# A change to a kernel

A Trainium2 kernel in Tile for eight cores. Each change is traced through the code before it is run; then its result is given, and at the end why.

## The inputs

From the reference program:

~~~python
kernel_name = 'mk_metaformer_d1_conv_nhwc768_r4_23c597'
~~~

The reference program's inputs, by name, type and shape, before any split over the cores:

~~~text
x: bfloat16 [2, 48, 48, 192]
L0_conv_registers: bfloat16 [16, 192]
L0_conv_qkv_w: bfloat16 [576, 192]
L0_conv_qkv_b: bfloat16 [576]
L0_conv_out_w: bfloat16 [192, 192]
L0_conv_out_b: bfloat16 [192]
L0_ffn_gate_w: bfloat16 [16, 192]
L0_ffn_w1: bfloat16 [16, 512, 192]
L0_ffn_w2: bfloat16 [16, 192, 512]
L0_ffn_w3: bfloat16 [16, 512, 192]
L0_ffn_sw1: bfloat16 [1024, 192]
L0_ffn_sw2: bfloat16 [192, 1024]
L0_ffn_sw3: bfloat16 [1024, 192]
~~~

## The kernel

This version passes the check below.

~~~python
import numpy as np
import ml_dtypes
import concourse.bass as bass
import concourse.tile as tile
from concourse import mybir
from concourse.kernels.custom_comms.mesh import tile_mesh_allgather_device
BF = mybir.dt.bfloat16
F16 = mybir.dt.float16
F32 = mybir.dt.float32
I32 = mybir.dt.int32
U32 = mybir.dt.uint32
U16 = mybir.dt.uint16
ACT = mybir.ActivationFunctionType
ALU = mybir.AluOpType
AX = mybir.AxisListType
PSUM = bass.MemoryType.PSUM
DRAM = bass.MemoryType.DRAM
CS = [0, 7, 14, 21, 28, 35, 41]
QR = [(0, 10), (4, 17), (11, 24), (18, 31), (25, 38), (32, 44), (38, 48)]
QOFF = [0, 120, 276, 432, 588, 744, 888]
NEG = -1.0e30
GC = [0, 10, 20, 30, 38, 48]
TS = [120, 120, 120, 96, 120]
TB = [0, 120, 240, 360, 456, 576]
CAP = 128
def input_shard_spec():
    return {}
def _consts():
    b = np.zeros((32, 1008), np.float32)
    for t in range(7):
        q0, q1 = QR[t]
        nq = q1 - q0
        blk = np.zeros((32, 12, nq), np.float32)
        for r in range(12):
            blk[r, r, :] = 1.0
        for i in range(7):
            kc = CS[t] + i
            for q in range(q0, q1):
                s = min(max(q - 3, 0), 41)
                ok = s <= kc <= s + 6 and not (t == 5 and kc == 41)
                blk[12 + i, :, q - q0] = 0.0 if ok else NEG
        b[:, QOFF[t]:QOFF[t] + 12 * nq] = blk.reshape(32, -1)
    mb = np.tile(b, (4, 1))
    mk = np.zeros((8, 32, 18, 7), np.float32)
    for p in range(8):
        for r in range(12):
            fq = 12 * p + r
            img, pos = divmod(fq, 48)
            s = min(max(pos - 3, 0), 41)
            for f in range(18):
                fk = 12 * p - 3 + f
                ok = 0 <= fk < 96 and fk // 48 == img and s <= fk % 48 <= s + 6
                mk[p, r, f, :] = 0.0 if ok else NEG
        for i in range(7):
            mk[p, 12 + i, :, i] = 1.0
        mk[p, 19] = 1.0
    mk = np.tile(mk.reshape(8, 32, 126), (1, 4, 1)).reshape(8 * 128, 126)
    ident = np.eye(128, dtype=np.float32)
    ir = np.zeros((128, 2, 192), np.float32)
    ir[:, 0, 0:128] = np.eye(128)
    for p in range(64, 128):
        ir[p, 1, 64 + p] = 1.0
    tri = np.triu(np.ones((128, 128), np.float32), 1)
    ones = np.ones((128, 128), np.float32)
    row = np.arange(128)
    cm = np.zeros((128, 4, 32), np.float32)
    cmk = np.zeros((128, 4, 16), np.float32)
    for j in range(4):
        cm[(row // 16) % 4 == j, j, :] = 1.0
        cmk[row // 32 == j, j, :] = 1.0
    cst = np.concatenate([ident, ir.reshape(128, 384), tri, ones, cm.reshape(128, 128), cmk.reshape(128, 64)], 1)
    bf = lambda a: np.ascontiguousarray(a).astype(ml_dtypes.bfloat16)
    return bf(mb), bf(mk), bf(cst)
def kernel(tc, ins, outs):
    nc = tc.nc
    v, s, g, pe, sp = nc.vector, nc.scalar, nc.gpsimd, nc.tensor, nc.sync
    x = ins["x"].rearrange("b h w d -> (b h w) d")
    qkv_w, qkv_b = ins["L0_conv_qkv_w"], ins["L0_conv_qkv_b"]
    regs, out_w, out_b = ins["L0_conv_registers"], ins["L0_conv_out_w"], ins["L0_conv_out_b"]
    gate_w = ins["L0_ffn_gate_w"]
    w1 = ins["L0_ffn_w1"].rearrange("e i d -> (e i) d")
    w3 = ins["L0_ffn_w3"].rearrange("e i d -> (e i) d")
    w2 = ins["L0_ffn_w2"].rearrange("e d i -> (e d) i")
    sw1, sw3, sw2 = ins["L0_ffn_sw1"], ins["L0_ffn_sw3"], ins["L0_ffn_sw2"]
    out = outs[0].rearrange("b h w d -> (b h w) d")
    mb_np, mk_np, cst_np = _consts()
    mb_d, mk_d, cst_d = (nc.inline_tensor(mb_np, name="c_mb"), nc.inline_tensor(mk_np, name="c_mk"),
                         nc.inline_tensor(cst_np, name="c_cst"))
    from contextlib import ExitStack
    with ExitStack() as es:
        W = es.enter_context(tc.sbuf_pool(name="wts", bufs=1))
        D = es.enter_context(tc.tile_pool(name="dr", bufs=1, space=DRAM))
        R = es.enter_context(tc.sbuf_pool(name="rot", bufs=2))
        P = es.enter_context(tc.tile_pool(name="ps", bufs=1, space=PSUM))
        ea = es.enter_context(ExitStack())
        A = ea.enter_context(tc.sbuf_pool(name="att", bufs=1, reuse_waits="tile"))
        pid = nc.partition_id()
        top = (12 * pid - 3 * ((pid + 7) >> 3)) * 48
        bot = (12 * pid + 12 - 3 * ((pid + 1) >> 3)) * 48
        top = top.with_bounds(min_val=0, max_val=4608 - 144)
        bot = bot.with_bounds(min_val=0, max_val=4608 - 144)
        own = pid * 576
        NB = {"s": 4, "m": 1, "o": 3}
        def ps(name, tag, dt=F32, n=512):
            return P.tile([128, n], dt, name=name, tag=tag, bufs=NB[tag])
        PEO = mybir.EngineType.PE
        es.enter_context(tc.manual_schedule(engines={mybir.EngineType.SP}))
        man = es.enter_context(ExitStack())
        man.enter_context(tc.manual_schedule(engines={PEO}))
        s.preload_act_table_set("natural_log_exp_and_others")
        xh = A.tile([108, 8, 192], BF, name="xh")
        s.dma_start(out=xh[18:90], in_=x[bass.ds(own, 576), :].rearrange("(p t) d -> p t d", t=8))
        def tr(dst, src):
            o = dst if len(dst.shape) == 3 else dst.rearrange("p (a f) -> p a f", a=1)
            sp.dma_start_transpose(out=o, in_=src)
        wq = A.tile([128, 2, 576], BF, name="wq")
        sp.dma_start(out=xh[0:18], in_=x[bass.ds(top, 144), :].rearrange("(p t) d -> p t d", t=8))
        sp.dma_start(out=xh[90:108], in_=x[bass.ds(bot, 144), :].rearrange("(p t) d -> p t d", t=8))
        tr(wq[:, 0, :], qkv_w[:, 0:128])
        tr(wq[:, 1, :], qkv_w[:, 64:192])
        cst = W.tile([128, 960], BF, name="cst")
        ident = cst[:, 0:128]
        ires = cst[:, 128:512].rearrange("p (a d) -> p a d", a=2)
        tri = cst[:, 512:640]
        ones = cst[:, 640:768]
        cm = cst[:, 768:896].rearrange("p (j e) -> p j e", j=4)
        cmk = cst[:, 896:960].rearrange("p (j e) -> p j e", j=4)
        g.dma_start(out=wq[96:97, 0, :], in_=qkv_b.rearrange("(a n) -> a n", a=1))
        g.dma_start(out=cst[:], in_=cst_d[:, :])
        mk = A.tile([128, 126], BF, name="mk")
        g.dma_start(out=mk[:], in_=mk_d[bass.ds(pid * 128, 128), :])
        mb = A.tile([128, 1008], BF, name="mb")
        g.dma_start(out=mb[:], in_=mb_d[:, :])
        rg = A.tile([128, 2, 16], BF, name="rg")
        tr(rg[:, 0, :], regs[:, 0:128])
        tr(rg[:, 1, :], regs[:, 64:192])
        gw = W.tile([128, 2, 16], BF, name="gw")
        xr = A.tile([128, 2, 576], BF, name="xr")
        wo = A.tile([96, 2, 192], BF, name="wo")
        s.dma_start(out=wo[:], in_=out_w.rearrange("(a p) d -> p a d", a=2))
        tr(xr[:, 0, :], x[bass.ds(own, 576), 0:128])
        tr(xr[:, 1, :], x[bass.ds(own, 576), 64:192])
        tr(gw[:, 0, :], gate_w[:, 0:128])
        tr(gw[:, 1, :], gate_w[:, 64:192])
        sw1t = W.tile([128, 2, 1024], BF, name="sw1t")
        sw3t = W.tile([128, 2, 1024], BF, name="sw3t")
        sw2t = W.tile([128, 8, 192], BF, name="sw2t")
        for a, c0 in ((0, 0), (1, 64)):
            tr(sw1t[:, a, :], sw1[:, c0:c0 + 128])
            tr(sw3t[:, a, :], sw3[:, c0:c0 + 128])
        tr(sw2t[:], sw2[:, :])
        w1t, w3t, w2t = [], [], []
        def ld_w(c):
            t1 = W.tile([128, 2, 2048], BF, name=f"w1t{c}")
            t3 = W.tile([128, 2, 2048], BF, name=f"w3t{c}")
            t2 = W.tile([128, 4, 768], BF, name=f"w2t{c}")
            for a, c0 in ((0, 0), (1, 64)):
                tr(t1[:, a, :], w1[c * 2048:(c + 1) * 2048, c0:c0 + 128])
                tr(t3[:, a, :], w3[c * 2048:(c + 1) * 2048, c0:c0 + 128])
            tr(t2[:], w2[c * 768:(c + 1) * 768, :])
            w1t.append(t1)
            w3t.append(t3)
            w2t.append(t2)
        ld_w(0)
        ld_w(1)
        ld_w(2)
        eps1 = W.tile([128, 2], F32, name="eps1")
        v.memset(eps1[:, 0:1], 1e-6)
        v.memset(eps1[:, 1:2], 1e-5)
        mhalf = W.tile([128, 1], F32, name="mhalf")
        v.memset(mhalf[:], -0.5)
        xn = A.tile([108, 8, 320], BF, name="xn")
        xnv = xn[:].rearrange("p t (a w) -> p t a w", a=2)
        v.memset(xn[:, :, 96:160], 0.0)
        v.memset(xn[:, :, 96:97], 1.0)
        wqk = A.tile([128, 2, 24, 32], BF, name="wqk")
        g.memset(wqk[:], 0.0)
        vv = A.tile([126, 7, 12, 32], BF, name="vv")
        g.memset(vv[:, :, :, 16:32], 1.0)
        kreg = A.tile([128, 4, 128], BF, name="kreg")
        g.memset(kreg[:], 0.0)
        vreg = A.tile([128, 3, 128], BF, name="vreg")
        g.memset(vreg[:], 0.0)
        rgp = A.tile([128, 2, 8, 16], BF, name="rgp")
        g.memset(rgp[:], 0.0)
        mt = [A.tile([128, 384], BF, name=f"mt{i}") for i in range(2)]
        for m_ in mt:
            g.memset(m_[:], 1.0)
        wop = A.tile([96, 2, 12, 32], BF, name="wop")
        g.memset(wop[:], 0.0)
        xn2 = W.tile([128, 5, 320], BF, name="xn2")
        xn2v = xn2[:].rearrange("p t (a w) -> p t a w", a=2)
        g.memset(xn2[:, :, 96:160], 0.0)
        io16 = W.tile([128, 16], F32, name="io16")
        g.iota(io16[:], pattern=[[1, 16]], base=0, channel_multiplier=0, allow_small_or_imprecise_dtypes=True)
        slid = W.tile([128, 16], F32, name="slid")
        g.iota(slid[:], pattern=[[128, 16]], base=0, channel_multiplier=1, allow_small_or_imprecise_dtypes=True)
        iob = W.tile([1, 16], BF, name="iob")
        g.iota(iob[:], pattern=[[128, 16]], base=0, channel_multiplier=0, allow_small_or_imprecise_dtypes=True)
        lim = W.tile([128, 16], F32, name="lim")
        g.iota(lim[:], pattern=[[128, 16]], base=128, channel_multiplier=0, allow_small_or_imprecise_dtypes=True)
        iot = W.tile([128, 576], F16, name="iot")
        g.iota(iot[:], pattern=[[1, 576]], base=0, channel_multiplier=0, allow_small_or_imprecise_dtypes=True)
        meta = xn2[:, :, 256:264].bitcast(F32)
        for i in range(5):
            g.iota(meta[:, i, 0:1], pattern=[[0, 1]], base=TB[i], channel_multiplier=1, allow_small_or_imprecise_dtypes=True)
        zt = A.tile([128, 2112], BF, name="zt")
        g.memset(zt[:], 0.0)
        xs = D.tile([2048, 264], U16, name="xs")
        st = A.tile([108, 8, 6], F32, name="st")
        mv = A.tile([108, 8, 2], F32, name="mv")
        rs = A.tile([108, 8], F32, name="rs")
        for t in range(8):
            v.bn_stats(out=st[:, t, :], in_=xh[:, t, :])
        for t in range(8):
            v.bn_aggr(out=mv[:, t, :], in_=st[:, t, :])
        s.activation(out=rs[:], in_=mv[:, :, 1], func=ACT.Ln, bias=eps1[0:108, 0:1])
        s.activation(out=rs[:], in_=rs[:], func=ACT.Exp, scale=-0.5)
        nb = A.tile([108, 8], F32, name="nb")
        v.scalar_tensor_tensor(out=nb[:], in0=mv[:, :, 0], scalar=-1.0, in1=rs[:], op0=ALU.mult, op1=ALU.mult)
        for t in range(8):
            o, i = xnv[:, t, :, 0:96], xh[:, t, :].rearrange("p (a d) -> p a d", a=2)
            if t in (5, 6, 7):
                s.activation(out=o, in_=i, func=ACT.Identity, scale=rs[:, t:t + 1], bias=nb[:, t:t + 1])
            else:
                v.tensor_scalar(out=o, in0=i, scalar1=mv[:, t, 0:1], scalar2=rs[:, t:t + 1], op0=ALU.subtract, op1=ALU.mult)
        wz = A.tile([128, 512], BF, name="wz")
        v.memset(wz[:], 0.0)
        def warm(n):
            pw = ps("pw", "m")
            for _ in range(n):
                pe.matmul(pw[:], lhsT=wz[:, 0:128], rhs=wz[:], start=True, stop=True, skip_group_check=True)
        warm(27)
        v.tensor_copy(wqk[32:64, 1, :, 0:16], wq[32:64, 1, 0:384].rearrange("p (h e) -> p h e", e=16))
        v.tensor_copy(wqk[64:128, 1, :, 0:16], wq[64:128, 1, 0:384].rearrange("p (h e) -> p h e", e=16))
        v.tensor_copy(wqk[0:97, 0, :, 0:16], wq[0:97, 0, 0:384].rearrange("p (h e) -> p h e", e=16))
        xf = A.tile([128, 2, 864], BF, name="xf")
        xk = A.tile([128, 2, 7, 126], BF, name="xk")
        pts = [ps(f"xt{a}", "s", BF, 1024) for a in range(2)]
        for t in range(8):
            for a in range(2):
                pe.transpose(pts[a][:, t * 108:(t + 1) * 108], xn[:, t, a * 128:(a + 1) * 128] if a == 0 else xn[:, t, 128:256],
                             ident[0:108, 0:108])
        warm(10)
        for a in range(2):
            o = xf[:, a, :].rearrange("p (q t) -> p q t", t=8)
            i = pts[a][:, 0:864].rearrange("p (t q) -> p q t", t=8)
            (v.tensor_copy if a == 0 else s.copy)(o, i)
        for a in range(2):
            f = xf[:, a, :].rearrange("p (f c) -> p f c", c=48)
            eng = (v, s)[a]
            cp = v.tensor_copy
            v.tensor_copy(xk[:, a, 0:6, :].rearrange("p t (f c) -> p t f c", c=7), f[:, :, 0:42].rearrange("p f (t c) -> p t f c", c=7))
            cp(xk[:, a, 6, :].rearrange("p (f c) -> p f c", c=7), f[:, :, 41:48])
        qT = A.tile([128, 3, 576], BF, name="qT")
        kT = A.tile([128, 3, 7, 126], BF, name="kT")
        ne = 0
        def ev(o, i):
            nonlocal ne
            ne += 1
            (v.tensor_copy if ne % 2 or ne > 10 else s.copy)(o, i)
        def wl(a, h0):
            return wqk[:, a, h0:h0 + 4, :].rearrange("p h e -> p (h e)")
        def do_q(gg, h):
            pq = ps("pq", "o")
            for a in range(2):
                pe.matmul(pq[:, 0:288], lhsT=wl(a, gg * 4), rhs=xf[:, a, 144 + h * 288:144 + h * 288 + 288],
                          start=(a == 0), stop=(a == 1))
            ev(qT[:, gg, h * 288:(h + 1) * 288], pq[:, 0:288])
        def do_k(gg, t0, t1):
            pk = ps("pk", "o")
            n = (t1 - t0) * 126
            for a in range(2):
                pe.matmul(pk[:, 0:n], lhsT=wl(a, 12 + gg * 4), rhs=xk[:, a, t0:t1, :].rearrange("p t n -> p (t n)"),
                          start=(a == 0), stop=(a == 1))
            ev(kT[:, gg, t0:t1, :].rearrange("p t n -> p (t n)"), pk[:, 0:n])
        def do_v(t):
            pv = ps("pv", "o")
            for a in range(2):
                pe.matmul(pv[0:126, 0:192], lhsT=xk[:, a, t, :], rhs=wq[:, a, 384:576], start=(a == 0), stop=(a == 1))
            v.tensor_copy(vv[:, t, :, 0:16], pv[0:126, 0:192].rearrange("p (h e) -> p h e", e=16))
        preg = A.tile([128, 2, 576], BF, name="preg")
        g.memset(preg[64:128, 1, :], 0.0)
        def do_kreg():
            v.memset(rg[96:97, 0, :], 1.0)
            pr = ps("pr", "m")
            for gg in range(3):
                for a in range(2):
                    pe.matmul(pr[:, gg * 16:gg * 16 + 16], lhsT=wl(a, 12 + gg * 4), rhs=rg[:, a, :],
                              start=(a == 0), stop=(a == 1))
            kv = kreg[:].rearrange("p a b -> p (a b)")
            for gg in range(3):
                v.tensor_tensor(out=kv[:, gg * 192:gg * 192 + 64].rearrange("p (j r) -> p j r", j=4),
                                in0=pr[:, gg * 16:gg * 16 + 16].unsqueeze(1).broadcast_to([128, 4, 16]), in1=cmk, op=ALU.mult)
        def do_vreg():
            for lo, hi, a in ((0, 97, 0), (32, 64, 1), (64, 128, 1)):
                g.tensor_copy(rgp[lo:hi, a, :, :], rg[lo:hi, a, :].unsqueeze(1).broadcast_to([hi - lo, 8, 16]))
            pr2 = ps("pr2", "m")
            for a in range(2):
                pe.matmul(pr2[:, 0:192], lhsT=rgp[:, a, :, :].rearrange("p j r -> p (j r)"), rhs=wq[:, a, 384:576],
                          start=(a == 0), stop=(a == 1))
            for gg in range(3):
                q = slice(64, 128) if gg == 1 else slice(0, 64)
                o = vreg[q, gg, :].rearrange("p (j e) -> p j e", j=4)
                v.tensor_tensor(out=o[:, :, 0:16], in0=pr2[q, gg * 64:gg * 64 + 64].rearrange("p (j e) -> p j e", j=4),
                                in1=cm[q, :, 0:16], op=ALU.mult)
                g.tensor_copy(o[:, :, 16:32], cm[q, :, 16:32])
        def do_sreg(pr_, h):
            p2 = ps("p2", "o")
            m = 128 if pr_ == 0 else 64
            ks = (0, 1) if pr_ == 0 else (3,)
            for sl_ in ks:
                gg = 2 if sl_ == 3 else sl_
                pe.matmul(p2[0:m, 0:288], lhsT=kreg[:, sl_, 0:m], rhs=qT[:, gg, h * 288:(h + 1) * 288],
                          start=(sl_ == ks[0]), stop=(sl_ == ks[-1]))
            s.activation(out=preg[0:m, pr_, h * 288:(h + 1) * 288], in_=p2[0:m, 0:288], func=ACT.Exp, scale=0.25)
        woT = W.tile([128, 3, 192], BF, name="woT")
        def do_wo():
            g.tensor_copy(wop[:, :, :, 0:16], wo[:].rearrange("p a (h e) -> p a h e", e=16))
            po = ps("po", "m", BF, 1024)
            for gg in range(3):
                for a in range(2):
                    pe.transpose(po[:, gg * 192 + a * 96:gg * 192 + a * 96 + 96],
                                 wop[:, a, gg * 4:gg * 4 + 4, :].rearrange("p h e -> p (h e)"), ident[0:96, 0:96])
            v.tensor_copy(woT[:].rearrange("p g d -> p (g d)"), po[:, 0:576])
            g.dma_start(out=woT[16:17, 0, :], in_=out_b.rearrange("(a n) -> a n", a=1))
        oT = [W.tile([128, 384], BF, name=f"oT{a}") for a in range(5)]
        rr = W.tile([128, 5, 12], F32, name="rr")
        obank, closed = {}, {}
        def after(b, a):
            tc.add_manual_dep(b.ins, a.ins.name,
                              mybir.DependencyInfo(mybir.DependencyClass.NoSync, mybir.DependencyReason.DATA),
                              reason="order")
        qv = qT[:].rearrange("p g (r c) -> p g r c", c=48)
        prv = preg[:].rearrange("p g (r c) -> p g r c", c=48)
        shuf = [16 + i % 16 for i in range(32)]
        def open_q(a):
            ob = ps("ob", "o")
            obank[a] = ob
            w, n = GC[a + 1] - GC[a], TS[a]
            for gg in range(3):
                pe.matmul(ob[:, gg * n:(gg + 1) * n].rearrange("p (r c) -> p r c", c=w), lhsT=vreg[:, gg, :],
                          rhs=prv[:, gg // 2, :, GC[a]:GC[a + 1]], start=(gg == 0), stop=False, skip_group_check=True)
            if 3 * n % 32:
                pe.matmul(ob[:, 3 * n:3 * n + 24], lhsT=vreg[:, 0, :], rhs=preg[:, 0, 0:24], start=False, stop=False,
                          skip_group_check=True)
        def close_q(a):
            ob = obank[a]
            nb = (3 * TS[a] + 31) // 32
            n = nb * 32
            b3 = lambda t_: t_.rearrange("p (b r) -> p b r", r=32)
            d = R.tile([128, 384], F32, name="d", tag="d")
            v.transpose(out=d[:, 0:n], in_=ob[:, 0:n])
            v.reciprocal(rr[:, a, 0:nb], b3(d[:, 0:n])[:, :, 16])
            m_ = mt[a % 2]
            v.tensor_tensor(out=b3(m_[:, 0:n])[:, :, 0:16], in0=b3(d[:, 0:n])[:, :, 0:16],
                            in1=rr[:, a, 0:nb].unsqueeze(2).broadcast_to([128, nb, 16]), op=ALU.mult)
            closed[a] = v.transpose(out=oT[a][:, 0:n], in_=m_[:, 0:n])
        pbuf, lastexp = {}, {}
        def scores(t, pair):
            q0, q1 = QR[t]
            nq = q1 - q0
            n = 12 * nq
            js = (0, 1) if pair == 0 else (2, 3)
            sb = {j: ps("sc", "s") for j in js}
            for j in js:
                sl = slice(32 * j, 32 * j + 32)
                pe.matmul(sb[j][0:126, 0:3 * n].rearrange("p (g n) -> p g n", g=3), lhsT=mk[sl, :],
                          rhs=mb[sl, QOFF[t]:QOFF[t] + n].unsqueeze(1).broadcast_to([32, 3, n]), start=True, stop=False,
                          skip_group_check=True, tile_position=(32 * j, 0))
            for gg in range(3):
                for j in js:
                    sl = slice(32 * j, 32 * j + 32)
                    pe.matmul(sb[j][0:126, gg * n:(gg + 1) * n].rearrange("p (r c) -> p r c", c=nq),
                              lhsT=kT[sl, gg, t, :], rhs=qv[sl, gg, :, q0:q1], start=False, stop=(gg == 2),
                              skip_group_check=True, tile_position=(32 * j, 0))
            for j in js:
                p = R.tile([126, 468], BF, name="p", tag="p", bufs=10)
                lastexp[0] = s.activation(out=p[:, 0:3 * n], in_=sb[j][0:126, 0:3 * n], func=ACT.Exp, scale=0.25)
                pbuf[t, j] = p
        last = {0: 1, 1: 3, 2: 4, 3: 5, 4: 6}
        def av(t):
            q0, q1 = QR[t]
            nq = q1 - q0
            n = 12 * nq
            ov = [(a, max(q0, GC[a]), min(q1, GC[a + 1])) for a in range(5)]
            ov = [(a, c0, c1) for a, c0, c1 in ov if c0 < c1]
            for a, c0, c1 in ov:
                if a not in obank:
                    open_q(a)
            for a, c0, c1 in ov:
                w, m = GC[a + 1] - GC[a], TS[a]
                for gg in range(3):
                    for j in range(4):
                        pe.matmul(obank[a][32 * j:32 * j + 32, gg * m:(gg + 1) * m]
                                  .rearrange("p (r c) -> p r c", c=w)[:, :, c0 - GC[a]:c1 - GC[a]],
                                  lhsT=vv[:, t, gg * 4 + j, :],
                                  rhs=pbuf[t, j][:, gg * n:(gg + 1) * n].rearrange("p (r c) -> p r c", c=nq)[:, :, c0 - q0:c1 - q0],
                                  start=False, stop=False, skip_group_check=True, tile_position=(0, 32 * j))
            for a in range(5):
                if last[a] == t:
                    close_q(a)
        xrq = W.tile([128, 2, 576], BF, name="xrq")
        def do_xrq():
            for a in range(2):
                for q in range(5):
                    g.tensor_copy(xrq[:, a, TB[q]:TB[q + 1]].rearrange("p (r c) -> p r c", r=12),
                                  xr[:, a, :].rearrange("p (r c) -> p r c", c=48)[:, :, GC[q]:GC[q + 1]])
        xrf = xrq
        ts = [W.tile([128, 192], F32, name=f"ts{i}") for i in range(5)]
        xT2 = W.tile([128, 2, 576], BF, name="xT2")
        sel = [W.tile([128, 16], BF, name=f"sel{i}") for i in range(5)]
        scs = []
        pows, later = {}, []
        slots = xn2[:, :, 262:266].bitcast(F32)
        def post(i, late):
            k = TS[i]
            bank = ps("post", "m" if i < 2 else "o")
            rt = lambda nm, shp, dt=F32: W.tile(shp, dt, name=f"{nm}{i}")
            pp = bank
            for gg in range(3):
                pe.matmul(pp[0:k, 0:192], lhsT=oT[i][:, gg * k:(gg + 1) * k], rhs=woT[:, gg, :], start=(gg == 0), stop=False)
            for a in range(2):
                pe.matmul(pp[0:k, 0:192], lhsT=xrf[:, a, TB[i]:TB[i + 1]], rhs=ires[:, a, :], start=False, stop=(a == 1))
            st2, mv2, rs2 = rt("st2", [128, 6]), rt("mv2", [128, 2]), rt("rs2", [128, 1])
            v.bn_stats(out=st2[0:k], in_=pp[0:k, 0:192])
            v.bn_aggr(out=mv2[0:k], in_=st2[0:k])
            v.tensor_scalar(out=rs2[0:k], in0=mv2[0:k, 1:2], scalar1=1e-5, scalar2=None, op0=ALU.add)
            pows[i] = g.tensor_tensor(out=rs2[0:k], in0=rs2[0:k], in1=mhalf[0:k], op=ALU.pow)
            (s.copy if late else v.tensor_copy)(ts[i][0:k], pp[0:k, 0:192])
            v.tensor_scalar(out=xn2v[0:k, i, :, 0:96], in0=ts[i][0:k].rearrange("p (a d) -> p a d", a=2),
                            scalar1=mv2[0:k, 0:1], scalar2=rs2[0:k], op0=ALU.subtract, op1=ALU.mult)
            yield
            px = bank[:].bitcast(BF)[:, 384:640]
            for a in range(2):
                pe.transpose(px[:, a * 128:a * 128 + k], xn2[0:k, i, a * 128:a * 128 + 128], ident[0:k, 0:k])
            (s.copy if late else v.tensor_copy)(xT2[:, :, TB[i]:TB[i + 1]], px.rearrange("p (a n) -> p a n", a=2)[:, :, 0:k])
            yield
            pg = bank[:, 320:336]
            for a in range(2):
                pe.matmul(pg[0:k, 0:16], lhsT=xT2[:, a, TB[i]:TB[i + 1]], rhs=gw[:, a, :], start=(a == 0), stop=(a == 1))
            m8, i8 = rt("m8", [128, 8]), rt("i8", [128, 8], U32)
            s12 = rt("s12", [128, 2, 16], BF)
            nm, ex = rt("nm", [128, 1]), rt("ex", [128, 17])
            lg = pg[0:k, 0:16]
            v.max(out=m8[0:k], in_=lg)
            v.max_index(out=i8[0:k], in_max=m8[0:k], in_values=lg)
            v.tensor_tensor(out=s12[0:k], in0=io16[0:k].unsqueeze(1).broadcast_to([k, 2, 16]),
                            in1=i8[0:k, 0:2].unsqueeze(2).broadcast_to([k, 2, 16]), op=ALU.is_equal)
            v.tensor_tensor(out=sel[i][0:k], in0=s12[0:k, 0, :], in1=s12[0:k, 1, :], op=ALU.add)
            v.tensor_scalar(out=nm[0:k], in0=m8[0:k, 0:1], scalar1=(-0.5 if late else -1.0), scalar2=None, op0=ALU.mult)
            sm, r2 = meta[0:k, i, 1:2], meta[0:k, i, 2:3]
            if late:
                after(s.activation(out=ex[0:k, 0:16], in_=lg, func=ACT.Tanh, scale=0.5, bias=nm[0:k]), lastexp[0])
                after(s.activation(out=ex[0:k, 16:17], in_=m8[0:k, 1:2], func=ACT.Tanh, scale=0.5, bias=nm[0:k]), lastexp[0])
            else:
                s.activation(out=ex[0:k, 0:16], in_=lg, func=ACT.Exp, bias=nm[0:k], accum_out=sm)
                lastexp[1] = s.activation(out=ex[0:k, 16:17], in_=m8[0:k, 1:2], func=ACT.Exp, bias=nm[0:k])
            yield
            prk = bank[:, 336:352]
            pe.matmul(prk[0:k, 0:16], lhsT=ones[0:1, 0:k], rhs=iob[:], start=True, stop=False)
            for i2 in range(i):
                pe.matmul(prk[0:k, 0:16], lhsT=ones[0:TS[i2], 0:k], rhs=sel[i2][0:TS[i2]], start=False, stop=False)
            pe.matmul(prk[0:k, 0:16], lhsT=tri[0:k, 0:k], rhs=sel[i][0:k], start=False, stop=True)
            ov, rk, sli, jk = rt("ov", [128, 16]), rt("rk", [128, 16]), rt("sli", [128, 2], I32), rt("jk", [128, 16])
            v.tensor_tensor(out=ov[0:k], in0=prk[0:k, 0:16], in1=lim[0:k], op=ALU.is_ge)
            v.scalar_tensor_tensor(out=rk[0:k], in0=ov[0:k], scalar=65536.0, in1=prk[0:k, 0:16], op0=ALU.mult, op1=ALU.add)
            for h in range(2):
                v.scalar_tensor_tensor(out=jk[0:k], in0=s12[0:k, h, :], scalar=1.0, in1=rk[0:k], op0=ALU.mult, op1=ALU.mult,
                                       accum_out=slots[0:k, i, h:h + 1])
            v.tensor_copy(sli[0:k], slots[0:k, i, :])
            if late:
                v.tensor_scalar(out=ex[0:k], in0=ex[0:k], scalar1=-1.0, scalar2=1.0, op0=ALU.mult, op1=ALU.add)
                v.reciprocal(ex[0:k, 0:16], ex[0:k, 0:16])
                v.reciprocal(r2, ex[0:k, 16:17])
                v.tensor_reduce(out=sm, in_=ex[0:k, 0:16], axis=AX.X, op=ALU.add)
            else:
                v.tensor_scalar(out=sm, in0=sm, scalar1=0.5, scalar2=8.0, op0=ALU.mult, op1=ALU.add)
                v.tensor_scalar(out=r2, in0=ex[0:k, 16:17], scalar1=0.5, scalar2=0.5, op0=ALU.mult, op1=ALU.add)
            for h in range(2):
                sc = g.indirect_dma_start(out=xs[:], out_offset=bass.IndirectOffsetOnAxis(ap=sli[0:k, h:h + 1], axis=0),
                                          in_=xn2[0:k, i, 0:264].bitcast(U16), in_offset=None, bounds_check=2047, oob_is_err=False)
                later.append((i, sc))
                for o in scs:
                    tc.declare_no_dep(sc.ins, o.ins, reason="distinct rows")
                scs.append(sc)
            yield
        active = []
        def slot():
            for p in list(active):
                try:
                    next(p)
                except StopIteration:
                    active.remove(p)
        for gg in range(3):
            for h in range(2):
                do_q(gg, h)
        for gg in range(3):
            do_k(gg, 0, 4)
        scores(0, 0)
        do_kreg()
        scores(0, 1)
        do_v(0)
        do_v(1)
        for gg in range(3):
            do_k(gg, 4, 7)
        scores(1, 0)
        do_vreg()
        for h in range(2):
            do_sreg(0, h)
        do_v(2)
        for h in range(2):
            do_sreg(1, h)
        scores(1, 1)
        do_wo()
        do_xrq()
        g.dma_start(out=xs[0:1024, :].rearrange("(p t) c -> p (t c)", t=8), in_=zt[:].bitcast(U16))
        g.dma_start(out=xs[1024:2048, :].rearrange("(p t) c -> p (t c)", t=8), in_=zt[:].bitcast(U16))
        po_ = [post(i, i > 0) for i in range(5)]
        nx = lambda i: next(po_[i], None)
        slotA = {5: (0,), 6: (1,)}
        slotB = {3: (0,), 4: (0,), 5: (0, 1), 6: (2, 1)}
        for t in range(1, 7):
            if t > 1:
                scores(t, 0)
                if t == 2:
                    av(0)
                for i in slotA.get(t, ()):
                    nx(i)
                if t < 6:
                    do_v(t + 1)
                scores(t, 1)
                av(t - 1)
            for i in slotB.get(t, ()):
                nx(i)
        av(6)
        ea.close()
        B = es.enter_context(tc.sbuf_pool(name="moe", bufs=1, reuse_waits="tile"))
        hs = B.tile([128, 8, 576], BF, name="hs")
        acc = None
        def silu_mult(bank, n, o):
            sg = R.tile([128, 240], BF, name="sg", tag="sg", bufs=3)
            after(s.activation(out=sg[:, 0:n], in_=bank[:, 0:n], func=ACT.Silu), lastexp[0])
            i0, i1 = bank[:, n:2 * n], sg[:, 0:n]
            if len(o.shape) == 3:
                i0, i1 = (t_.rearrange("p (b c) -> p b c", b=2) for t_ in (i0, i1))
            v.tensor_tensor(out=o, in0=i0, in1=i1, op=ALU.mult)
        def shared(ibs, c):
            n = c.stop - c.start
            bank = ps("sh", "s")
            first = True
            for wi, w_ in enumerate((sw1t, sw3t)):
                for bi, ib in enumerate(ibs):
                    o0 = (wi * len(ibs) + bi) * n
                    for a in range(2):
                        pe.matmul(bank[:, o0:o0 + n], lhsT=w_[:, a, ib * 128:ib * 128 + 128], rhs=xT2[:, a, c],
                                  start=first, stop=(a == 1), skip_group_check=True)
                        first = False
            if len(ibs) == 1:
                silu_mult(bank, n, hs[:, ibs[0], c])
            else:
                silu_mult(bank, 2 * n, hs[:, ibs[0]:ibs[0] + 2, c])
        acc = [None] * 3
        def aslot(i, k):
            return acc[i // 2][0:k, (i % 2) * 192:(i % 2) * 192 + 192]
        def zdown(i):
            k = TS[i]
            if i % 2 == 0:
                acc[i // 2] = ps("acc", "o")
            for ib in range(8):
                pe.matmul(aslot(i, k), lhsT=hs[:, ib, TB[i]:TB[i + 1]], rhs=sw2t[:, ib, :],
                          start=(ib == 0 and i % 2 == 0), stop=False, skip_group_check=True)
        c0, c1_ = slice(0, 240), slice(240, 456)
        seq = [0, 1, "1", "2", 2, 3, "3", "1", "2", 4, 5, "4", "3", "2", 6, "3", "4", 7, "4", "3", "4", "1"]
        for u in seq:
            if isinstance(u, str):
                nx(int(u))
            else:
                shared((u,), c0)
        for p_ in po_:
            for _ in p_:
                pass
        zdown(0)
        zdown(1)
        for ib in range(8):
            shared((ib,), c1_)
        zdown(2)
        zdown(3)
        for ib in range(0, 8, 2):
            shared((ib, ib + 1), slice(456, 576))
        zdown(4)
        for i, sc in later:
            after(sc, pows[{0: 1, 1: 3}.get(i, 4)])
        tb = B.tile([128, 16, 4], F32, name="tb")
        rd = []
        xe = []
        for c in range(4):
            xc = B.tile([128, 2, 512], BF, name=f"xe{c}")
            xe.append(xc)
            for a in range(2):
                rd.append(sp.dma_start_transpose(out=xc[:, a, :].bitcast(U16).rearrange("p (a f) -> p a f", a=1),
                                                 in_=xs[c * 512:c * 512 + 512, a * 128:a * 128 + 128]))
            if c == 0:
                rd.append(s.dma_start(out=tb[:].bitcast(U16), in_=xs[:, 256:264].rearrange("(e p) c -> p e c", p=128)))
        ld_w(3)
        for r_ in rd:
            for sc in scs:
                tc.add_manual_dep(r_.ins, sc.ins.name,
                                  mybir.DependencyInfo(mybir.DependencyClass.Sync, mybir.DependencyReason.DATA),
                                  reason="scatter rows")
        wsl = W.tile([128, 16], F32, name="wsl")
        t1_ = W.tile([128, 16], F32, name="t1_")
        t2_ = W.tile([128, 16], F32, name="t2_")
        v.tensor_scalar(out=t1_[:], in0=tb[:, :, 1], scalar1=2.0, scalar2=-16.0, op0=ALU.mult, op1=ALU.add)
        v.reciprocal(t1_[:], t1_[:])
        v.tensor_scalar(out=t2_[:], in0=tb[:, :, 2], scalar1=2.0, scalar2=-2.0, op0=ALU.mult, op1=ALU.add)
        v.tensor_tensor(out=wsl[:], in0=tb[:, :, 3], in1=slid[:], op=ALU.not_equal)
        v.tensor_tensor(out=wsl[:], in0=wsl[:], in1=t2_[:], op=ALU.mult)
        v.scalar_tensor_tensor(out=wsl[:], in0=wsl[:], scalar=1.0, in1=t1_[:], op0=ALU.add, op1=ALU.mult)
        ys, hts = [], []
        def comb(ex):
            C = R.tile([128, 576], BF, name="C", tag="C", bufs=3)
            v.tensor_scalar(out=C[:], in0=iot[:], scalar1=tb[:, ex, 0:1], scalar2=wsl[:, ex:ex + 1],
                            op0=ALU.is_equal, op1=ALU.mult)
            for i in range(5):
                k = TS[i]
                pe.matmul(aslot(i, k), lhsT=C[:, TB[i]:TB[i + 1]], rhs=ys[ex][:], start=False, stop=(ex == 15),
                          skip_group_check=True)
        def down(ex):
            c, el = divmod(ex, 4)
            py = ps("py", "m")
            for ib in range(4):
                pe.matmul(py[:, 0:192], lhsT=hts[ex][:, ib * 128:ib * 128 + 128], rhs=w2t[c][:, ib, el * 192:el * 192 + 192],
                          start=(ib == 0), stop=(ib == 3))
            y = R.tile([128, 192], BF, name="y", tag="y", bufs=3)
            s.copy(y[:], py[:, 0:192])
            ys.append(y)
        for ex in range(16):
            c, el = divmod(ex, 4)
            p1 = ps("pe1", "s")
            p3 = ps("pe3", "s")
            for (pt_, wt) in ((p1, w1t[c]), (p3, w3t[c])):
                for ib in range(4):
                    o0 = el * 512 + ib * 128
                    for a in range(2):
                        pe.matmul(pt_[:, ib * 128:ib * 128 + 128], lhsT=wt[:, a, o0:o0 + 128],
                                  rhs=xe[c][:, a, el * 128:el * 128 + 128], start=(a == 0), stop=(a == 1))
            sg = R.tile([128, 512], BF, name="sge", tag="sge")
            s.activation(out=sg[:], in_=p1[:], func=ACT.Silu)
            ht = R.tile([128, 512], BF, name="ht", tag="ht")
            v.tensor_tensor(out=ht[:], in0=p3[:], in1=sg[:], op=ALU.mult)
            hts.append(ht)
            if ex >= 1:
                down(ex - 1)
            if ex >= 2:
                comb(ex - 2)
        down(15)
        comb(14)
        comb(15)
        every = B.tile([96, 48, 192], BF, name="every")
        grp = [list(range(8))]
        res = []
        for i in range(5):
            k = TS[i]
            r_ = W.tile([k, 192], BF, name=f"res{i}")
            v.tensor_tensor(out=r_[:], in0=aslot(i, k), in1=ts[i][0:k], op=ALU.add)
            res.append(r_)
        ov_ = out.rearrange("(n w) d -> n w d", w=48)
        with tc.collective(replica_groups=grp, shared_outs=[every[:]], sems=6) as cc:
            for i in range(5):
                cs = slice(GC[i], GC[i + 1])
                inc = cc.remote_dma_broadcast_einops(
                    every[:, cs, :], res[i][:].rearrange_multi_partition("(r w) d -> r w d", r=12),
                    remote_sem=cc.sems[i], local_sem=cc.sems[5], repeat="R r w d -> S (R r) w d")
                cc.wait_inc(cc.sems[i], inc, acquire=[every[:, cs, :]])
            cc.wait_inc(cc.sems[5], 5 * nc.gpsimd.remote_dma_broadcast_local_sem_inc,
                        acquire_for_writing=[r_[:] for r_ in res], block_collective=True)
        for i in range(5):
            (sp, s)[i % 2].dma_start(out=ov_[:, GC[i]:GC[i + 1], :], in_=every[:, GC[i]:GC[i + 1], :])
~~~

## The check

Each version is built for the chip and then run in the instruction-level simulator with its race detector on. The run must end, and the outputs must be finite and agree with the reference within bounds. A version can fail by a data race, a semaphore race, a deadlock, NaN or inf, wrong values, a read of memory that it has not written, or a refusal by the build. The simulator fills memory that was never written with NaN and refuses most reads of bytes that still belong to an earlier tile. Tile gives a tile its slot at its first write; tiles of one tag take their slots in the order in which the code first writes them, while other ready work may be reordered; a deadlock over slots is found when the kernel is built.

## Change 1, to the kernel above

~~~diff
--- before.py
+++ after.py
@@ -107,7 +107,7 @@
         es.enter_context(tc.manual_schedule(engines={mybir.EngineType.SP}))
         man = es.enter_context(ExitStack())
         man.enter_context(tc.manual_schedule(engines={PEO}))
-        s.preload_act_table_set("natural_log_exp_and_others")
+        s.preload_act_table_set("exp_and_others")
         xh = A.tile([108, 8, 192], BF, name="xh")
         s.dma_start(out=xh[18:90], in_=x[bass.ds(own, 576), :].rearrange("(p t) d -> p t d", t=8))
         def tr(dst, src):
@@ -164,9 +164,6 @@
         ld_w(0)
         ld_w(1)
         ld_w(2)
-        eps1 = W.tile([128, 2], F32, name="eps1")
-        v.memset(eps1[:, 0:1], 1e-6)
-        v.memset(eps1[:, 1:2], 1e-5)
         mhalf = W.tile([128, 1], F32, name="mhalf")
         v.memset(mhalf[:], -0.5)
         xn = A.tile([108, 8, 320], BF, name="xn")
@@ -176,18 +173,19 @@
         wqk = A.tile([128, 2, 24, 32], BF, name="wqk")
         g.memset(wqk[:], 0.0)
         vv = A.tile([126, 7, 12, 32], BF, name="vv")
-        g.memset(vv[:, :, :, 16:32], 1.0)
         kreg = A.tile([128, 4, 128], BF, name="kreg")
         g.memset(kreg[:], 0.0)
         vreg = A.tile([128, 3, 128], BF, name="vreg")
         g.memset(vreg[:], 0.0)
         rgp = A.tile([128, 2, 8, 16], BF, name="rgp")
         g.memset(rgp[:], 0.0)
+        wop = A.tile([96, 2, 12, 32], BF, name="wop")
+        g.memset(wop[:], 0.0)
+        g.tensor_copy(wop[:, :, :, 0:16], wo[:].rearrange("p a (h e) -> p a h e", e=16))
+        early = g.memset(vv[:, :, :, 16:32], 1.0)
         mt = [A.tile([128, 384], BF, name=f"mt{i}") for i in range(2)]
         for m_ in mt:
             g.memset(m_[:], 1.0)
-        wop = A.tile([96, 2, 12, 32], BF, name="wop")
-        g.memset(wop[:], 0.0)
         xn2 = W.tile([128, 5, 320], BF, name="xn2")
         xn2v = xn2[:].rearrange("p t (a w) -> p t a w", a=2)
         g.memset(xn2[:, :, 96:160], 0.0)
@@ -204,8 +202,6 @@
         meta = xn2[:, :, 256:264].bitcast(F32)
         for i in range(5):
             g.iota(meta[:, i, 0:1], pattern=[[0, 1]], base=TB[i], channel_multiplier=1, allow_small_or_imprecise_dtypes=True)
-        zt = A.tile([128, 2112], BF, name="zt")
-        g.memset(zt[:], 0.0)
         xs = D.tile([2048, 264], U16, name="xs")
         st = A.tile([108, 8, 6], F32, name="st")
         mv = A.tile([108, 8, 2], F32, name="mv")
@@ -214,8 +210,8 @@
             v.bn_stats(out=st[:, t, :], in_=xh[:, t, :])
         for t in range(8):
             v.bn_aggr(out=mv[:, t, :], in_=st[:, t, :])
-        s.activation(out=rs[:], in_=mv[:, :, 1], func=ACT.Ln, bias=eps1[0:108, 0:1])
-        s.activation(out=rs[:], in_=rs[:], func=ACT.Exp, scale=-0.5)
+        v.tensor_scalar(out=rs[:], in0=mv[:, :, 1], scalar1=1e-6, scalar2=None, op0=ALU.add)
+        g.tensor_tensor(out=rs[:], in0=rs[:], in1=mhalf[0:108].broadcast_to([108, 8]), op=ALU.pow)
         nb = A.tile([108, 8], F32, name="nb")
         v.scalar_tensor_tensor(out=nb[:], in0=mv[:, :, 0], scalar=-1.0, in1=rs[:], op0=ALU.mult, op1=ALU.mult)
         for t in range(8):
@@ -224,34 +220,11 @@
                 s.activation(out=o, in_=i, func=ACT.Identity, scale=rs[:, t:t + 1], bias=nb[:, t:t + 1])
             else:
                 v.tensor_scalar(out=o, in0=i, scalar1=mv[:, t, 0:1], scalar2=rs[:, t:t + 1], op0=ALU.subtract, op1=ALU.mult)
-        wz = A.tile([128, 512], BF, name="wz")
-        v.memset(wz[:], 0.0)
-        def warm(n):
-            pw = ps("pw", "m")
-            for _ in range(n):
-                pe.matmul(pw[:], lhsT=wz[:, 0:128], rhs=wz[:], start=True, stop=True, skip_group_check=True)
-        warm(27)
         v.tensor_copy(wqk[32:64, 1, :, 0:16], wq[32:64, 1, 0:384].rearrange("p (h e) -> p h e", e=16))
         v.tensor_copy(wqk[64:128, 1, :, 0:16], wq[64:128, 1, 0:384].rearrange("p (h e) -> p h e", e=16))
         v.tensor_copy(wqk[0:97, 0, :, 0:16], wq[0:97, 0, 0:384].rearrange("p (h e) -> p h e", e=16))
         xf = A.tile([128, 2, 864], BF, name="xf")
         xk = A.tile([128, 2, 7, 126], BF, name="xk")
-        pts = [ps(f"xt{a}", "s", BF, 1024) for a in range(2)]
-        for t in range(8):
-            for a in range(2):
-                pe.transpose(pts[a][:, t * 108:(t + 1) * 108], xn[:, t, a * 128:(a + 1) * 128] if a == 0 else xn[:, t, 128:256],
-                             ident[0:108, 0:108])
-        warm(10)
-        for a in range(2):
-            o = xf[:, a, :].rearrange("p (q t) -> p q t", t=8)
-            i = pts[a][:, 0:864].rearrange("p (t q) -> p q t", t=8)
-            (v.tensor_copy if a == 0 else s.copy)(o, i)
-        for a in range(2):
-            f = xf[:, a, :].rearrange("p (f c) -> p f c", c=48)
-            eng = (v, s)[a]
-            cp = v.tensor_copy
-            v.tensor_copy(xk[:, a, 0:6, :].rearrange("p t (f c) -> p t f c", c=7), f[:, :, 0:42].rearrange("p f (t c) -> p t f c", c=7))
-            cp(xk[:, a, 6, :].rearrange("p (f c) -> p f c", c=7), f[:, :, 41:48])
         qT = A.tile([128, 3, 576], BF, name="qT")
         kT = A.tile([128, 3, 7, 126], BF, name="kT")
         ne = 0
@@ -264,9 +237,11 @@
         def do_q(gg, h):
             pq = ps("pq", "o")
             for a in range(2):
-                pe.matmul(pq[:, 0:288], lhsT=wl(a, gg * 4), rhs=xf[:, a, 144 + h * 288:144 + h * 288 + 288],
+                pe.matmul(pq[:, 0:288].rearrange("p (r c) -> p r c", c=24), lhsT=wl(a, gg * 4),
+                          rhs=xf[:, a, 144:720].rearrange("p (r c) -> p r c", c=48)[:, :, h * 24:h * 24 + 24],
                           start=(a == 0), stop=(a == 1))
-            ev(qT[:, gg, h * 288:(h + 1) * 288], pq[:, 0:288])
+            ev(qT[:, gg, :].rearrange("p (r c) -> p r c", c=48)[:, :, h * 24:h * 24 + 24],
+               pq[:, 0:288].rearrange("p (r c) -> p r c", c=24))
         def do_k(gg, t0, t1):
             pk = ps("pk", "o")
             n = (t1 - t0) * 126
@@ -316,7 +291,6 @@
             s.activation(out=preg[0:m, pr_, h * 288:(h + 1) * 288], in_=p2[0:m, 0:288], func=ACT.Exp, scale=0.25)
         woT = W.tile([128, 3, 192], BF, name="woT")
         def do_wo():
-            g.tensor_copy(wop[:, :, :, 0:16], wo[:].rearrange("p a (h e) -> p a h e", e=16))
             po = ps("po", "m", BF, 1024)
             for gg in range(3):
                 for a in range(2):
@@ -324,6 +298,12 @@
                                  wop[:, a, gg * 4:gg * 4 + 4, :].rearrange("p h e -> p (h e)"), ident[0:96, 0:96])
             v.tensor_copy(woT[:].rearrange("p g d -> p (g d)"), po[:, 0:576])
             g.dma_start(out=woT[16:17, 0, :], in_=out_b.rearrange("(a n) -> a n", a=1))
+        wz = A.tile([128, 512], BF, name="wz")
+        v.memset(wz[:], 0.0)
+        def warm(n):
+            pw = ps("pw", "m")
+            for _ in range(n):
+                pe.matmul(pw[:], lhsT=wz[:, 0:128], rhs=wz[:], start=True, stop=True, skip_group_check=True)
         oT = [W.tile([128, 384], BF, name=f"oT{a}") for a in range(5)]
         rr = W.tile([128, 5, 12], F32, name="rr")
         obank, closed = {}, {}
@@ -492,34 +472,57 @@
                     next(p)
                 except StopIteration:
                     active.remove(p)
+        warm(24)
+        do_kreg()
+        do_vreg()
+        do_wo()
+        warm(4)
+        pts = [ps(f"xt{a}", "s", BF, 1024) for a in range(2)]
+        for t in range(8):
+            for a in range(2):
+                pe.transpose(pts[a][:, t * 108:(t + 1) * 108], xn[:, t, a * 128:(a + 1) * 128] if a == 0 else xn[:, t, 128:256],
+                             ident[0:108, 0:108])
+        warm(4)
+        for a in range(2):
+            o = xf[:, a, :].rearrange("p (q t) -> p q t", t=8)
+            i = pts[a][:, 0:864].rearrange("p (t q) -> p q t", t=8)
+            (v.tensor_copy if a == 0 else s.copy)(o, i)
+        for a in range(2):
+            f = xf[:, a, :].rearrange("p (f c) -> p f c", c=48)
+            eng = (v, s)[a]
+            cp = v.tensor_copy
+            v.tensor_copy(xk[:, a, 0:6, :].rearrange("p t (f c) -> p t f c", c=7), f[:, :, 0:42].rearrange("p f (t c) -> p t f c", c=7))
+            cp(xk[:, a, 6, :].rearrange("p (f c) -> p f c", c=7), f[:, :, 41:48])
         for gg in range(3):
-            for h in range(2):
-                do_q(gg, h)
+            do_q(gg, 0)
         for gg in range(3):
-            do_k(gg, 0, 4)
+            do_k(gg, 0, 2)
         scores(0, 0)
-        do_kreg()
+        do_v(0)
         scores(0, 1)
-        do_v(0)
-        do_v(1)
+        for gg in range(3):
+            do_q(gg, 1)
+        for gg in range(3):
+            do_k(gg, 2, 4)
+        scores(1, 0)
         for gg in range(3):
             do_k(gg, 4, 7)
-        scores(1, 0)
-        do_vreg()
         for h in range(2):
             do_sreg(0, h)
-        do_v(2)
+        do_v(1)
+        scores(1, 1)
         for h in range(2):
             do_sreg(1, h)
-        scores(1, 1)
-        do_wo()
+        do_v(2)
+        zt = A.tile([128, 2112], BF, name="zt")
+        g.memset(zt[:], 0.0)
         do_xrq()
         g.dma_start(out=xs[0:1024, :].rearrange("(p t) c -> p (t c)", t=8), in_=zt[:].bitcast(U16))
         g.dma_start(out=xs[1024:2048, :].rearrange("(p t) c -> p (t c)", t=8), in_=zt[:].bitcast(U16))
         po_ = [post(i, i > 0) for i in range(5)]
         nx = lambda i: next(po_[i], None)
-        slotA = {5: (0,), 6: (1,)}
-        slotB = {3: (0,), 4: (0,), 5: (0, 1), 6: (2, 1)}
+        slotA = {6: (0,)}
+        slotB = {3: (0,), 4: (0,), 5: (0,), 6: (1,)}
         for t in range(1, 7):
             if t > 1:
                 scores(t, 0)
@@ -533,19 +536,25 @@
                 av(t - 1)
             for i in slotB.get(t, ()):
                 nx(i)
-        av(6)
-        ea.close()
-        B = es.enter_context(tc.sbuf_pool(name="moe", bufs=1, reuse_waits="tile"))
-        hs = B.tile([128, 8, 576], BF, name="hs")
+        hs = W.tile([128, 8, 576], BF, name="hs")
         acc = None
-        def silu_mult(bank, n, o):
+        def silu_mult(bank, n, o, th):
             sg = R.tile([128, 240], BF, name="sg", tag="sg", bufs=3)
-            after(s.activation(out=sg[:, 0:n], in_=bank[:, 0:n], func=ACT.Silu), lastexp[0])
-            i0, i1 = bank[:, n:2 * n], sg[:, 0:n]
+            a_ = s.activation(out=sg[:, 0:n], in_=bank[:, 0:n], func=ACT.Tanh if th else ACT.Silu, scale=0.5 if th else 1.0)
+            after(a_, lastexp[0])
+            if th:
+                lastexp[2] = a_
+                v.scalar_tensor_tensor(out=sg[:, 0:n], in0=sg[:, 0:n], scalar=1.0, in1=bank[:, 0:n], op0=ALU.add, op1=ALU.mult)
+            else:
+                after(a_, lastexp[2])
+            i0, i1 = sg[:, 0:n], bank[:, n:2 * n]
             if len(o.shape) == 3:
                 i0, i1 = (t_.rearrange("p (b c) -> p b c", b=2) for t_ in (i0, i1))
-            v.tensor_tensor(out=o, in0=i0, in1=i1, op=ALU.mult)
-        def shared(ibs, c):
+            if th:
+                v.scalar_tensor_tensor(out=o, in0=i0, scalar=0.5, in1=i1, op0=ALU.mult, op1=ALU.mult)
+            else:
+                v.tensor_tensor(out=o, in0=i0, in1=i1, op=ALU.mult)
+        def shared(ibs, c, th=False):
             n = c.stop - c.start
             bank = ps("sh", "s")
             first = True
@@ -557,9 +566,9 @@
                                   start=first, stop=(a == 1), skip_group_check=True)
                         first = False
             if len(ibs) == 1:
-                silu_mult(bank, n, hs[:, ibs[0], c])
+                silu_mult(bank, n, hs[:, ibs[0], c], th)
             else:
-                silu_mult(bank, 2 * n, hs[:, ibs[0]:ibs[0] + 2, c])
+                silu_mult(bank, 2 * n, hs[:, ibs[0]:ibs[0] + 2, c], th)
         acc = [None] * 3
         def aslot(i, k):
             return acc[i // 2][0:k, (i % 2) * 192:(i % 2) * 192 + 192]
@@ -570,25 +579,53 @@
             for ib in range(8):
                 pe.matmul(aslot(i, k), lhsT=hs[:, ib, TB[i]:TB[i + 1]], rhs=sw2t[:, ib, :],
                           start=(ib == 0 and i % 2 == 0), stop=False, skip_group_check=True)
-        c0, c1_ = slice(0, 240), slice(240, 456)
-        seq = [0, 1, "1", "2", 2, 3, "3", "1", "2", 4, 5, "4", "3", "2", 6, "3", "4", 7, "4", "3", "4", "1"]
-        for u in seq:
-            if isinstance(u, str):
-                nx(int(u))
-            else:
-                shared((u,), c0)
+        tl = [slice(TB[i], TB[i + 1]) for i in range(5)]
+        c1_ = slice(240, 456)
+        F = {0: [((b, b + 1), tl[0], True) for b in range(0, 8, 2)], 1: [((b, b + 1), tl[1], True) for b in range(0, 8, 2)],
+             2: [((b,), c1_) for b in range(8)], 4: [((b, b + 1), tl[4]) for b in range(0, 8, 2)]}
+        def f(i):
+            if F[i]:
+                shared(*F[i].pop(0))
+        f(0)
+        f(0)
+        av(6)
+        nx(1)
+        ea.close()
+        B = es.enter_context(tc.sbuf_pool(name="moe", bufs=1, reuse_waits="tile"))
+        nx(2)
+        f(0)
+        nx(1)
+        f(0)
+        for i in (1, 2):
+            f(1)
+            nx(3 if i == 1 else 1)
+            nx(2)
+        f(1)
+        nx(4)
+        nx(3)
+        f(1)
+        nx(2)
+        nx(3)
+        f(2)
+        nx(4)
+        f(2)
+        nx(3)
+        nx(4)
+        f(2)
+        f(2)
+        nx(4)
+        f(2)
+        zdown(0)
+        zdown(1)
         for p_ in po_:
             for _ in p_:
                 pass
-        zdown(0)
-        zdown(1)
-        for ib in range(8):
-            shared((ib,), c1_)
-        zdown(2)
-        zdown(3)
-        for ib in range(0, 8, 2):
-            shared((ib, ib + 1), slice(456, 576))
-        zdown(4)
+        for _ in range(3):
+            f(2)
+        for _ in range(4):
+            f(4)
+        for i in (2, 3, 4):
+            zdown(i)
         for i, sc in later:
             after(sc, pows[{0: 1, 1: 3}.get(i, 4)])
         tb = B.tile([128, 16, 4], F32, name="tb")
~~~

### Trace

1. Hunks in order.
 - Preloaded ACT set becomes `exp_and_others`.
 - `eps1` is removed.
 - The `vv`, `wop` and `mt` fills are reordered, and the `wop` copy is hoisted out of `do_wo`.
 - `zt` moves later.
 - `rs` is computed by add on VectorE and `pow` on GpSimd.
 - The warm-up block and the `xn` transposes move down.
 - `do_q` splits by columns (24 each) instead of by rows.
 - `do_kreg`, `do_vreg` and `do_wo` run first. `do_k` is split 0-2, 2-4, 4-7.
 - `slotA`/`slotB` are thinned.
 - `hs` moves from pool `moe` to `wts`.
 - `silu_mult` gains a Tanh form.
 - The tail is driven by `F`, `f(i)` and `nx(i)`. Tags touched: "s", "m", "o", `sg`.

2. Is anything left naming `eps1`? Its only reader was the Ln activation, which is gone. `post` uses the immediate 1e-5. The new `rs` is (var + 1e-6) to the power -0.5, with `mhalf[0:108].broadcast_to([108, 8])` holding -0.5 from `v.memset(mhalf[:], -0.5)`. All operands are fp32 in SBUF, which GpSimd may touch, and `post` already uses the same op. The value equals exp(-0.5 ln(var + eps)).

3. Preloaded set: Exp and Tanh share `exp_and_others`, and the Trainium skill lists cheap functions such as copy as filler in every set. Silu needs another set, and the build places a load before each activation that needs one. The preload therefore decides speed only.

4. Who writes `wop` before the transposes? `g.memset(wop[:], 0.0)`, then `g.tensor_copy(wop[:, :, :, 0:16], wo[:]...)`. `wo` was declared and its DMA traced earlier. `zt` is filled immediately before its two DMAs into `xs`. `wz` is memset before `warm(24)`. `vv[..., 16:32]` is still set, under the unused name `early`.

5. `do_kreg`, `do_vreg` and `do_wo` now come first. `wqk` is filled by three VectorE copies traced above them; `rg`, `cm`, `cmk` and `ident` come from DMAs traced above. `do_kreg` sets `rg[96:97, 0, :]` to 1 before `do_vreg` copies `rg` into `rgp`, the same relative order as before. Tag "m" has one bank, taken in sequence pw, pr, pr2, po, pw, pw. PE is in manual order and matches that sequence, and each reader (the VectorE multiplies and the `woT` copy) needs nothing later on PE. No cycle arises.

6. `do_q` columns: the rhs is `xf[:, a, 144:720]` as 12 rows of 48, columns h*24 to h*24+24. Output is 12*24 = 288 in `pq`, copied to the matching columns of `qT`. Could a score read an unwritten column? `scores(0, *)` reads 0-10 with h=0 done; `scores(1, 0)` reads 4-17 after both halves. `do_sreg` reads rows 0-5 and 6-11 over all columns, also after both. `kT`: t=0 is inside `do_k(gg, 0, 2)`, t=1 too, and t=2 to 6 are written before `scores(2, 0)`. `preg` is complete before `av(0)` at t=2. `do_v` covers 0, 1, 2, then 3 to 6 in the loop.

7. Tag `p`, 10 slots: 8 tiles before the loop, then `scores(2, 0)` makes 10, and `av(0)` releases 4 before `scores(2, 1)`. At t=6, tiles 24-27 need 14-17 free. Those belong to t=3 and t=4, consumed by `av(3)` and `av(4)`, traced earlier. That closes.

8. Post stages. `post(0)`: t=3, 4, 5 in slotB, then t=6 in slotA, four stages, complete. `post(1)` begins at t=6 slotB, so the single "m" bank is free by then. Its later stages come after `av(6)`, after the third `f(0)`, and at i=2 in the loop. `post(2)`: before the third `f(0)`, i=1, i=2, after the fourth `f(1)`. `post(3)`: i=1, then after `nx(4)`, then twice more. `post(4)`: four, the last before `zdown(0)`.
 `sel` order: the prk matmul of post 2 needs `sel[1]`, written in stage 3 of post 1, earlier. Post 3 stage 4 follows post 2 stage 3, and post 4 comes last.

9. Tag "o", 3 banks: at `av(3)` (columns 18-31) obanks 1, 2 and 3 are open, filling all three. The `pv` of `do_v(5)` is traced before `av(3)` opens bank 3, and its copy frees it. After `av(6)` every obank is closed, so posts 2, 3 and 4 take the three. All their stages precede `zdown(0)`, so `acc` finds free banks.

10. `F` trips. F[0]: two `f(0)` before `av(6)`, two after; `xT2` tile 0 was written at t=4. F[1]: four, the first after post 1 stage 2. F[2]: five plus three; the first is after stage 2 of posts 2 and 3, so columns 240-456 exist. F[4]: four after post 4. The counts 4, 4, 8, 4 exhaust the lists before the matching `zdown`. Bank width: 4*120 = 480 and 2*216 = 432, both under 512 fp32; `sg` holds 240 or 216 of 240.

11. Tanh form: `sg` = (tanh(x/2)+1)*x, then `o` = 0.5*sg*w3, which is silu(x)*w3. Each VectorE op has one PSUM input. `lastexp[2]` is set by the first `f(0)`, before any Silu reads it. Precision loss is a bf16 rounding of tanh, small in absolute terms.

12. Scatter edges: `after(sc, pows[...])` makes post 0 scatters follow pow 1, post 1 follow pow 3, the rest pow 4. Does pow 1 need post 0's scatter? It needs only the "m" bank, released by VectorE reads. Pow 4 is traced before post 2's scatter. No loop.

13. Space: `hs` (9216 bytes) now coexists with `att`. With 32-byte padding, `wts`: weights and constants 103360; mhalf to iot 4608; woT, oT, rr, xrq 7552; ts, xT2, sel 6304; post tiles 5*576 = 2880; wsl group 192; res 1920; hs 9216; total 136032. `rot`: 3072+9600+1440+3456+1152+2048+2048 = 22816. `att`: 53376. Sum 212224. The limit is 224-16, about 208 KiB, or about 212,800. It fits by about 600 bytes. Pool `moe` needs 26880, less than `att`. Small builder constants are not shown and could eat into the margin; the printed lines fit.

14. Weighing: no unwritten read, slot cycle or wrong value was found. The riskiest place is the margin of about 600 bytes, closed by the byte sum. The riskiest new access is the `f(0)` read of `xT2` before `av(6)`, closed by `slotB` giving post 0 its stage 2 at t=4. The forecast is a pass, with a refusal for space as the residual risk.

Verdict before the run: it passes the check (chance of passing: 77 in 100).

### Result

The version passed the check.

## Why change 1 passed

A near version deadlocked:

~~~text
concourse.bass_interp.DeadlockException: Deadlock detected!
Tile post_853 (needed by I-854, InstMatmult from kernel.py::402) is waiting for a slot of tag 'm' of pool 'ps' (bufs=1); all of that tag's slots are held by post_669.
If the tiles on a line above must be live at the same time, raise bufs= for their tag or give some of them another tag.
Core 0, ins I-855, InstMatmult from kernel.py::402 deadlocked waiting for instruction I-854, InstMatmult from kernel.py::402 to start in instruction I-855
Core 0, ins I-856, InstMatmult from kernel.py::402 deadlocked waiting for instruction I-855, InstMatmult from kernel.py::402 to start in instruction I-856
[cut]
~~~

From that version to this one:

~~~diff
--- before.py
+++ after.py
@@ -522,6 +522,6 @@
         po_ = [post(i, i > 0) for i in range(5)]
         nx = lambda i: next(po_[i], None)
-        slotA = {6: (1,)}
-        slotB = {3: (0,), 4: (0,), 5: (0,), 6: (0,)}
+        slotA = {6: (0,)}
+        slotB = {3: (0,), 4: (0,), 5: (0,), 6: (1,)}
         for t in range(1, 7):
             if t > 1:
@@ -588,7 +588,7 @@
                 shared(*F[i].pop(0))
         f(0)
-        nx(1)
         f(0)
         av(6)
+        nx(1)
         ea.close()
         B = es.enter_context(tc.sbuf_pool(name="moe", bufs=1, reuse_waits="tile"))
~~~

The place most likely to break is the single "m" bank (`NB = {"s": 4, "m": 1, "o": 3}`). `post(0)` and `post(1)` both take it with `ps("post", "m" if i < 2 else "o")`, and each keeps it through four `next` calls, up to the VectorE reads of `prk` that follow the `prk` matmuls.

Here `slotB` gives `post(0)` its stages at t = 3, 4 and 5, and `slotA = {6: (0,)}` gives the fourth. `post(1)` starts only afterwards, through `6: (1,)` in `slotB`.

In the near version, `slotA = {6: (1,)}` ran `post(1)` stage 1 before `slotB`'s `6: (0,)` ran `post(0)` stage 4. PE is under `manual_schedule`, so its matmuls keep code order. The new tile's first matmul waited for the bank, while the `prk` matmuls that had to finish before its release stood behind it on PE. The message fits: `post_853`, needed by I-854, waits while `post_669` holds every slot of tag 'm'; I-855 and I-856 queue behind. Only `post(0)` and `post(1)` make a tile named `post` on tag 'm', and `post(0)` starts first, so `post_669` is its bank and `post_853` is that of `post(1)`. The moved `nx(1)` is stage 2 of `post(1)` in both versions and has no part in this wait.

The deciding rule comes from the code (one buffer, fixed PE order) and the message. The original kernel was protected by `5: (0, 1)`: stage 4 of `post(0)`, then stage 1 of `post(1)`.

On a chip. No chip run of this version is shown, and a pass in the simulator leaves that open.

The trace in hindsight. The forecast was right. Step 8 decided it: it counted four `post(0)` stages and then the start of `post(1)`, though it did not spell out the cycle that the opposite order makes.

Step 12 is false in "It needs only the "m" bank, released by VectorE reads": `s.activation(out=ex[0:k, 0:16], in_=lg, ...)` also reads that bank on ScalarE, and `post(1)` needs `oT[1]` too.

Step 4 is false in "filled immediately before its two DMAs": `do_xrq()` stands between.

Step 3's "Silu needs another set" is a guess; no table shown lists Silu.

Step 13's sums recount to 212224, about 600 bytes under about 212,800. The pass settles its doubt that unseen builder constants might use up that margin.

To carry over. When staged generators share a one-buffer PSUM tag and PE runs in manual order, list the `next` calls in code order and check that one generator's last matmul on the bank comes before another's first write.
